# A change to a kernel

A Trainium2 kernel in raw Bass. Each change is traced through the code before it is run; then its result is given, and at the end why.

## The inputs

From the reference program:

~~~python
kernel_name = 'mk_macaron_d1_jaxref_r4_82ab8d'
~~~

The reference program's inputs, by name, type and shape:

~~~text
L0_attn_x: float32 [8, 1024, 256]
L0_attn_w_qkv: float32 [768, 256]
L0_attn_w_gated: float32 [256, 256]
L0_attn_w_proj: float32 [256, 256]
L0_attn_gn_weight: float32 [256]
L0_attn_gn_bias: float32 [256]
L0_ffn_router_w: float32 [256, 8]
L0_ffn_w1: float32 [8, 256, 1024]
L0_ffn_w2: float32 [8, 1024, 256]
L0_ffn_bias: float32 [1, 1, 256]
~~~

## The kernel

This version passes the check below. Parts that the changes do not touch are left out, as marked.

~~~python
import numpy as np
import concourse.bass as bass
from concourse import mybir
from contextlib import ExitStack
DT = mybir.dt
ALU = mybir.AluOpType
ACT = mybir.ActivationFunctionType
AX = mybir.AxisListType
P = 128
B, T, C = 8, 1024, 256
N = B * T
NT = T // P
KC = C // P
H, D = 16, 16
HH = H // KC
HB = P // 2
E, TOPK, FF = 8, 2, 1024
# ... lines 18 to 35 left out
        at += n
    return out, at
# ... lines 38 to 48 stand in the diff
        m = bank_of(kind, b, j)
        nth[m][kind, b, j] = len(nth[m]) + 1 + (B * NT if m == 0 else 0)
    for b in range(-1, B):
        for kind, shift, j in BANK_FILLS:
# ... lines 53 to 55 left out
    for kind, shift, j in DRAIN_FILLS:
        fill(kind, B + shift, j)
    return nth
def macaron_kernel(nc, x_in, w_qkv, w_gated, w_proj, gn_w, gn_b, router_w, w1, w2, f_bias,
# ... lines 60 to 62 left out
    with ctx:
        def sb(name, shape, dt=fp32, mem=ctx):
            return mem.enter_context(nc.sbuf_tensor(name, shape, dt))
        def sems(prefix, names):
# ... lines 67 to 72 stand in the diff
        K_ = {n: cst[:, a:b] for n, (a, b) in at.items()}
        ident, before, causal, headmean = (K_[n] for n in ("ident", "before", "causal", "headmean"))
# ... lines 75 to 97 stand in the diff
        pos = sb("pos", [P, TOPK, NT, E])
        base = sb("base", [P, TOPK, E])
        rank0 = sb("rank0", [P, TOPK, E])
        red = sb("red", [P, 4, NT])
# ... lines 102 to 107 left out
        with ExitStack() as mem:
# ... lines 109 to 122 left out
            wraw = sb("wraw", [P, 10, C], fp32, mem)
        rope = sb("rope", [P, NT, 2, 2 * C])
        xnh, xnl = sb("xnh", [P, KC, T], f32r), sb("xnl", [P, KC, T], f32r)
        qk = sb("qk", [P, 2, 2 * C])
        qkT = sb("qkT", [P, 2, 2 * KC, P])
        qm = sb("qm", [P, 2, KC, 2, P])
# ... lines 129 to 135 stand in the diff
        ygh, ygl = sb("ygh", [P, KC, T], f32r), sb("ygl", [P, KC, T], f32r)
        banks = ctx.enter_context(nc.psum_tensor("bank", [P, 8, 512], fp32))
        bank = [banks[:, i, :] for i in range(8)]
        nth = fill_numbers()
# ... lines 140 to 155 stand in the diff
        def tile_sum(j, t, end):
            if end:
                return bank[2 + 2 * (j % 2) + t][:, 0:C]
# ... lines 159 to 163 left out
        def _(sp):
# ... lines 165 to 259 left out
            def front_load(b):
                if b >= 1:
                    sp.wait_ge(A.xn, b * NT)
                sp.dma_start(xb[:], acc1_t[b, :, :, :]).then_inc(A.x, 16)
            def residual_load(b):
                if b == B - 1:
# ... lines 266 to 278 stand in the diff
                sp.dma_start(rope[:, t, :, :], rope_in[t, :, :, :]).then_inc(S0.rope, 16)
            front_load(1)
            for b in range(B):
                if b >= 2:
                    residual_store(b - 2)
# ... lines 284 to 292 stand in the diff
            residual_store(B - 1)
            ffn(1)
            sp.wait_ge(F[1].add, NG * GT * 16)
        @block.gpsimd
        def _(pool):
# ... lines 298 to 312 left out
            def half_bias(b, j):
                if not 0 <= b < B:
# ... lines 315 to 322 stand in the diff
            for b in range(B):
# ... lines 324 to 416 left out
            def residual_power(b):
                if 0 <= b < B:
                    power(R[1], lnr, b)
# ... lines 420 to 444 left out
            def drain():
# ... lines 446 to 454 stand in the diff
                half_bias(B - 2, 3)
# ... lines 456 to 461 left out
        def _(pe):
# ... lines 463 to 591 left out
            pe.wait_ge(R[0].sm_r, 2 * B + 1)
            pe.wait_ge(S0.wraw, 48)
            for n in range(20):
                j, k = n // KC, n % KC
# ... lines 596 to 602 stand in the diff
                m = bank_of(kind, b, j)
                if nth[m][kind, b, j] > 1:
                    pe.wait_ge(frees[m], nth[m][kind, b, j] - 1)
                return bank[m], fulls[m]
            def split_product(out, x_h, x_l, w_h, w_l, weights_left=False):
                n = 0
                for k in range(KC):
                    for x, w in ((x_h, w_h), (x_h, w_l), (x_l, w_h)):
                        a, c = (w, x) if weights_left else (x, w)
                        last = pe.matmul(out, a(k), c(k), start=(n == 0), stop=(n == 3 * KC - 1))
                        n += 1
                return last
            def w_parts(first, n):
                return (lambda k: wTh[:, k, first:first + n]), (lambda k: wTl[:, k, first:first + n])
            def x_parts(first, n):
                return (lambda k: xnh[:, k, first:first + n]), (lambda k: xnl[:, k, first:first + n])
# ... lines 619 to 627 left out
            def project(n):
# ... lines 629 to 634 left out
                split_product(bank[0][:], *x_parts(i * P, P), *w_parts(W_QK, 2 * C)).then_inc(A.qk, 1)
            def project_values(n):
                if not 0 <= n < B * NT:
                    return
# ... lines 639 to 645 stand in the diff
                m, half = j % 2, j // 2
                pe.wait_ge(A.t_r, nth[2]["front", b, 2 * half + 1])
                o, full = claim("gate", b, j)
                split_product(o[:], *x_parts(half * 512, 512), *w_parts(W_G + m * P, P), True).then_inc(full, 1)
            def turn(n):
# ... lines 651 to 653 left out
                o, full = claim("turn", n // NT, n % NT)
# ... lines 655 to 715 left out
            def head_means(b):
# ... lines 717 to 719 left out
                o, full = claim("means", b, 0)
                pe.matmul(o[:, 0:KC], headmean, gmv[:, :, 0], start=True, stop=True).then_inc(full, 1)
            def head_variances(b):
                if not 0 <= b < B:
                    return
# ... lines 725 to 781 stand in the diff
                pe.wait_ge(R[1].link, b * LINKS + SCAN_LINK)
                o, full = claim("counts", b, 0)
# ... lines 784 to 786 left out
            def sequence(b):
# ... lines 788 to 792 left out
                turn(n + 1)
                memory(n)
# ... lines 795 to 813 stand in the diff
                new_state(n + 2, 1)
# ... lines 815 to 824 left out
                turn(n + 4)
                memory(n + 3)
                new_state(n + 3, 1)
# ... lines 828 to 838 stand in the diff
                new_state(n + 4, 1)
                gate(b, 2)
                new_state(n + 5, 0)
                project(n + 7)
                memory(n + 4)
# ... lines 844 to 867 stand in the diff
                new_state(n + 7, 0)
                project_values(n + 8)
                attend(n + 6)
# ... lines 871 to 901 stand in the diff
            for n in range(WARM):
                pe.transpose(bank[7][:, 0:P], ident, ident)
# ... lines 904 to 909 left out
            pe.wait_ge(A.v_r, len(nth[1]))
            pe.wait_ge(A.t_r, len(nth[2]))
            ffn(1)
        @block.scalar
# ... lines 914 to 922 stand in the diff
                if b >= 1:
                    if j == NT // 2 - 1:
                        act.wait_ge(R[0].sm, b)
# ... lines 926 to 928 left out
            for b in range(B):
                act.wait_ge(R[0].lnnm, b + 1)
                act.wait_ge(R[0].half, b + 1)
                for j in range(NT // 2):
                    for t in range(2 * j, 2 * j + 2):
                        normalise(R[0], ln0[b], xa[:, b, t, :], xa[:, b], t)
# ... lines 935 to 947 stand in the diff
                    for k in range(KC):
                        act.wait_ge(f.xT, xT_value + k)
                        act.activation(xh[j % 2][:, k, :], bank[6 + k][:], ACT.Copy).then_inc(f.xh, 1)
# ... lines 951 to 1007 left out
            def filled(kind, b, j):
                m = bank_of(kind, b, j)
                act.wait_ge(fulls[m], nth[m][kind, b, j])
                return bank[m], frees[m]
# ... lines 1012 to 1018 left out
            def front_evac(b, j):
                if not 0 <= b < B:
                    return
                o, free = filled("front", b, j)
                act.activation(xnh[:, :, 2 * j * P:(2 * j + 2) * P].rearrange("p k (t x) -> p t k x", t=2),
                               o[:].rearrange("p (t k x) -> p t k x", t=2, k=KC), ACT.Copy).then_inc(A.f, 1)
            def values(n):
                if not 0 <= n < B * NT:
                    return
                o, free = filled("values", n // NT, n % NT)
                if n >= 2:
# ... lines 1030 to 1036 stand in the diff
                o, free = filled("turn", n // NT, n % NT)
                if n >= 2:
                    act.wait_ge(A.y, n - 1)
                full = o[:].rearrange("p (m x) -> p m x", x=P)
# ... lines 1041 to 1076 left out
            def last_head_norm(j):
# ... lines 1078 to 1082 left out
                for k in range(KC):
                    act.activation(by_tile(yg[:, k, :])[:, 2 * j:2 * j + 2, :], spaced(yT[:, k, :])[:, 2 * j:2 * j + 2, :], ACT.Identity,
                                   bias=gsm[:, 6, k:k + 1], scale=gsm[:, 4, k:k + 1]).then_inc(A.yg, 1)
# ... lines 1086 to 1089 left out
            def residual_norm(b, j):
                if not 0 <= b < B:
                    return
                if j == 0:
                    act.wait_ge(R[1].lnnm, b + 1)
# ... lines 1095 to 1114 stand in the diff
                values(n + 1)
# ... lines 1116 to 1127 stand in the diff
                values(n + 3)
# ... lines 1129 to 1154 left out
                front_evac(b + 1, 2)
                output(n + 6)
                values(n + 8)
                queries(n + 8)
                residual_norm(b - 1, 0)
                front_evac(b + 1, 3)
# ... lines 1161 to 1194 stand in the diff
            ffn(1)
        @block.vector
        def _(dve):
            def tile_stats(S, ln, x, t):
                dve.bn_stats(ln.st[:, t, :], x[:, t, :]).then_inc(S.lnst, 1)
# ... lines 1200 to 1211 left out
            def norm_shift(S, ln, b):
                dve.wait_ge(S.lnrs, b + 1)
                dve.scalar_tensor_tensor(ln.nm[:], ln.mv[:, 0], -0.5, ln.rs[:], ALU.mult, ALU.mult).then_inc(S.lnnm, 1)
# ... lines 1215 to 1220 left out
                def did(ins):
                    ins.then_inc(S.link, 1)
                    n[0] += 1
# ... lines 1224 to 1227 left out
            def choice_steps(r, b):
                S = R[r]
# ... lines 1230 to 1241 left out
            def second_steps(r, b):
                S = R[r]
# ... lines 1244 to 1253 left out
            def first_choices(b):
                S = R[0]
# ... lines 1256 to 1266 left out
            def residual_choices(b):
                if not 0 <= b < B:
# ... lines 1269 to 1285 stand in the diff
            def places(b, part):
                if not 0 <= b < B:
                    return
                S = R[1]
# ... lines 1290 to 1329 left out
            def first_places(b):
                S = R[0]
# ... lines 1332 to 1363 left out
            def slot_entries(r, b):
                if not 0 <= b < B:
                    return
                S = R[r]
                did, after, n = steps(S, b, PLACE_LINK)
                after(PLACE_LINK)
                did(dve.tensor_scalar(sel[:, 4, :], sel[:, 3, :], float(CAP), None, ALU.is_le))
                did(dve.tensor_tensor(sel[:, 5, :], sel[:, 3, :], sel[:, 0, :], ALU.subtract))
                after(PLACE_LINK + 1)
                did(dve.tensor_scalar(sel[:, 6, :], sel[:, 4, :], -BIG, BIG + SLOTS - 1.0, ALU.mult, ALU.add))
                did(dve.scalar_tensor_tensor(pay[:, b, :, 1], sel[:, 2, :], 0.5, sel[:, 4, :], ALU.mult, ALU.mult))
                after(PLACE_LINK + 4)
                dve.tensor_tensor(idx[:, b], sel[:, 5, :], sel[:, 6, :], ALU.add).then_inc(S.pay, 1)
                dve.wait_ge(S.pay, b + 1)
                assert n[0] == LINKS
            def start_route(r):
                dve.memset(base[:], 0.0).then_inc(S0.base, 1)
                if r == 0:
# ... lines 1382 to 1388 stand in the diff
                dve.wait_ge(X0[b], 16)
                for t in range(NT):
                    tile_stats(R[0], ln0[b], xa[:, b], t)
# ... lines 1392 to 1407 left out
            for b in range(B):
# ... lines 1409 to 1413 left out
                slot_entries(0, b)
# ... lines 1415 to 1423 stand in the diff
                    for k in range(KC):
                        dve.wait_ge(f.xh, xh_value + k)
                        dve.tensor_tensor(xl[j % 2][:, k, :], bank[6 + k][:], xh[j % 2][:, k, :].bitcast(fp32), ALU.subtract).then_inc(f.xl, 1)
# ... lines 1427 to 1469 left out
            def front_stats(b, j):
# ... lines 1471 to 1474 left out
                for t in range(2 * j, 2 * j + 2):
                    tile_stats(A, lnf, xb, t)
            def front_variance(b):
# ... lines 1478 to 1485 stand in the diff
                dve.wait_ge(A.f, b * (NT // 2) + j + 1)
                s = slice(2 * j * P, (2 * j + 2) * P)
                wide_k = lambda a: a.rearrange("p k (t x) -> p t k x", t=2)
                dve.tensor_tensor(wide_k(xnl[:, :, s]), bank[2][:].rearrange("p (t k x) -> p t k x", t=2, k=KC), wide_k(xnh[:, :, s].bitcast(fp32)),
                                  ALU.subtract).then_inc(A.t_r, 1)
# ... lines 1491 to 1512 left out
            def carry(n, blk):
                if not 0 <= n < B * NT:
                    return
                dve.wait_ge(A.st, 2 * n + blk + 1)
                if n >= 3:
                    dve.wait_ge(A.y, n - 2)
                dve.tensor_tensor(state[:, (2 * n + blk) % 8, :, :], bank[7][:, 0:KC * 32].rearrange("p (k x) -> p k x", k=KC),
                                  K_["pairmask"].unsqueeze(1).to_broadcast([P, KC, 32]), ALU.mult).then_inc(A.st_r, 1)
# ... lines 1521 to 1593 left out
            def last_low(j):
                s = slice(2 * j * P, (2 * j + 2) * P)
                dve.wait_ge(A.ygh, (B - 1) * KC + j + 1)
                dve.tensor_tensor(ygl[:, :, s], yg[:, :, s], ygh[:, :, s].bitcast(fp32), ALU.subtract).then_inc(A.ygl, 1)
            def residual(b, j):
                if not 0 <= b < B:
# ... lines 1600 to 1619 stand in the diff
            def residual_shift(b):
# ... lines 1621 to 1634 stand in the diff
                rotate(n + 2)
                carry(n + 1, 0)
# ... lines 1637 to 1644 left out
                carry(n + 2, 0)
# ... lines 1646 to 1652 stand in the diff
                places(b - 2, 0)
# ... lines 1654 to 1663 left out
                rotate(n + 5)
# ... lines 1665 to 1675 stand in the diff
                places(b - 2, 3)
# ... lines 1677 to 1752 stand in the diff
            for b in range(-1, B):
# ... lines 1754 to 1769 stand in the diff
ROW = 16
# ... lines 1771 to 1791 left out
    half = np.arange(0, D, 2, dtype=np.float32)
# ... lines 1793 to 1796 left out
    scale = vec[None, :] ** ((t.astype(np.float64) - T // 2) / 512.0)[:, None]
# ... lines 1798 to 1822 left out
~~~

## The check

Each version is built for the chip and then run in the instruction-level simulator with its race detector on. The run must end, and the outputs must be finite and agree with the reference within bounds. A version can fail by a data race, a semaphore race, a deadlock, NaN or inf, wrong values, a read of memory that it has not written, or a refusal by the build. The simulator fills memory that was never written with NaN and refuses most reads of bytes that still belong to an earlier tile.

## Change 1, to the kernel above

~~~diff
--- before.py
+++ after.py
@@ -38,11 +38,11 @@
 class Names(dict):
     __getattr__ = dict.__getitem__
 def bank_of(kind, b, j):
-    if kind == "gate" or kind in ("out", "residual") and b == B - 1:
+    if kind == "gate" or kind == "out" and b == B - 1:
         return 1 + j % 2
-    if kind in ("logits", "back", "counts") and b >= B - 2:
+    if kind == "counts" and b >= B - 2:
         return 0
-    return 2 if kind in ("turn", "front", "residual") else 1
+    return 2 if kind in ("turn", "front") or kind == "out" and j == 1 else 1
 def fill_numbers():
     nth = {0: {}, 1: {}, 2: {}}
     def fill(kind, b, j):
@@ -67,6 +67,7 @@
             return Names({n: ctx.enter_context(nc.semaphore(f"{prefix}_{n}")) for n in names.split()})
         acc1 = nc.dram_tensor("acc1", [ROWS, C], fp32).ap()
         xn_d = nc.dram_tensor("xn_rows", [ROWS, C], fp32).ap()
+        part_d = nc.dram_tensor("logit_parts", [N, E], fp32).ap()
         slot_d = [nc.dram_tensor(f"slot_table{r}", [SLOTS, ROW], fp32).ap() for r in range(2)]
         at, ncol = const_at()
         cst = sb("cst", [P, ncol])
@@ -75,23 +76,25 @@
         ones = sb("ones", [P, P])
         hbias = sb("hbias", [P, C])
         gnw, gnb = sb("gnw", [P, KC]), sb("gnb", [P, KC])
-        rw, rwide = sb("rw", [P, KC, E]), sb("rwide", [P, KC, 32])
-        wTh, wTl = sb("wTh", [P, KC, 5 * C], f32r), sb("wTl", [P, KC, 5 * C], f32r)
-        W_QK, W_V, W_G, W_P = 0, 2 * C, 3 * C, 4 * C
+        rw, rwc = sb("rw", [P, KC, E]), sb("rwc", [P, KC, E])
+        wTh, wTl = sb("wTh", [P, KC, 5 * C + 2 * E], f32r), sb("wTl", [P, KC, 5 * C + 2 * E], f32r)
+        W_QK, W_V, W_G, W_P = 0, 2 * C, 3 * C + E, 4 * C + E
+        W_VR, W_PR = W_V + C, W_P + C
         zrow = sb("zrow", [P, GT, C])
-        xb = sb("xb", [P, NT, C])
-        xr = sb("xr", [P, NT, C])
+        xb_wide, xr_wide = sb("xb", [P, NT, C + E]), sb("xr", [P, NT, C + E])
+        xb, xr = (a[:].rearrange("p t c -> p (t c)")[:, 0:NT * C].rearrange("p (t c) -> p t c", c=C) for a in (xb_wide, xr_wide))
         xn_r = sb("xn_r", [P, NT, C])
+        part, spread = sb("part", [P, 2, NT, E]), sb("spread", [P, 2, NT])
         xrT = sb("xrT", [P, NT, KC, P])
         vz = sb("vz", [P, 2, H * 2 * D])
         def stats(n, mem=ctx):
             return Names(st=sb(n + "_st", [P, NT, 6], fp32, mem), mv=sb(n + "_mv", [P, 5, NT], fp32, mem),
                          rv=sb(n + "_rv", [P, NT], fp32, mem), rs=sb(n + "_rs", [P, NT], fp32, mem), nm=sb(n + "_nm", [P, NT], fp32, mem))
-        rows_of = lambda b: xb if b == B - 1 else xr
+        rows_of = lambda b: xb_wide if b == B - 1 else xr_wide
         lnf, lnr = stats("lnf"), stats("lnr")
         gst, gmv = sb("gst", [P, KC, NT, 6]), sb("gmv", [P, KC, 2])
         gsm, gdv = sb("gsm", [P, 8, KC]), sb("gdv", [P, KC, 2 * NT])
-        dl, ex, d2 = (sb(n, [P, NT, E]) for n in ("dl", "ex", "d2"))
+        dl, ex, d2, dls = (sb(n, [P, NT, E]) for n in ("dl", "ex", "d2", "dls"))
         key = sb("key", [P, TOPK, NT, E])
         oh = sb("oh", [P, TOPK, NT, E])
         cnt, scn = sb("cnt", [P, TOPK, E, NT]), sb("scn", [P, TOPK, E, NT])
@@ -129,7 +132,6 @@
         aw = sb("aw", [P, 2, 2, 2, KC, 2, HB])
         rt1, rt2 = sb("rt1", [P, 2, 2 * C]), sb("rt2", [P, 2, 2 * C])
         state = sb("state", [P, 8, KC, 32])
-        lg = sb("lg", [P, 2 * P])
         xn_f = sb("xn_f", [P, 4, C])
         gT, yT, yg = sb("gT", [P, KC, T]), sb("yT", [P, KC, T]), sb("yg", [P, KC, T])
         y0 = sb("y0", [P, KC, P])
@@ -140,16 +142,18 @@
         S0 = sems("setup", "const vec hvec rw zero acc_z out_z xn_z slot0 slot1 rope wraw wT wTh wTl bias memset base passed")
         X0 = [ctx.enter_context(nc.semaphore(f"first_x{b}")) for b in range(B)]
         RN = "lnst lnmv lnrv lnrs lnnm xn xnst exp link pay scat scat1 stored half "
-        R = [sems(f"route{r}", RN + ("trp xT xT_r sm sm_r cnt stored1 stored2", "x x_last")[r]) for r in range(2)]
+        R = [sems(f"route{r}", RN + ("trp xT xT_r sm sm_r cnt stored1 stored2", "x x_last scaled")[r]) for r in range(2)]
         F = [sems(f"ffn{r}", "w1raw w2raw w1h w1l w2h w2l tab0 tab1 tab2 tab3 rows0 rows1 rows2 rows3 xe0 xe1 xT xh xl up gelu hh hl down y add")
              for r in range(2)]
-        A = sems("attn", "x lnst lnmv lnrv lnrs lnnm xn qk qk_r v v_r t t_r roped sc aw y y_r st st_r f "
+        A = sems("attn", "part x lnst lnmv lnrv lnrs lnnm xn qk qk_r v v_r t t_r roped sc aw y y_r st st_r f "
                          "gst gst2 gmv gs_r glink grs gaff yg moved gated ygh ygl")
         block = ctx.enter_context(nc.Block())
+        col_of = lambda j: j * P + (E if j * P >= 3 * C else 0)
         tok = lambda a: a[0:N, :].rearrange("(b t p) c -> b p t c", t=NT, p=P)
         acc1_t = tok(acc1)
         wide = lambda a: a[0:N, :].rearrange("(b p t) c -> b p t c", t=NT, p=P)
         x_w, acc1_w, xn_w, out_w = wide(x_in), wide(acc1), wide(xn_d), wide(out)
+        part_t, part_w = tok(part_d), wide(part_d)
         spare = lambda a: a[N:ROWS, :].rearrange("(t p) c -> p t c", p=P)
         spaced = lambda a: a.rearrange("p (q t) -> p t q", t=NT)
         by_tile = lambda a: a.rearrange("p (t q) -> p t q", t=NT)
@@ -266,13 +270,21 @@
                     sp.wait_ge(A.xn, B * NT)
                 elif b >= 1:
                     sp.wait_ge(R[1].stored, b * 16)
-                sp.dma_start(rows_of(b)[:], acc1_w[b, :, :, :]).then_inc(R[1].x_last if b == B - 1 else R[1].x, 16)
+                sp.dma_start(rows_of(b)[:, :, 0:C], acc1_w[b, :, :, :]).then_inc(R[1].x_last if b == B - 1 else R[1].x, 16)
+            def part_store(b):
+                sp.wait_ge(A.v_r, nth[1]["values", b, NT - 1])
+                sp.dma_start(part_t[b, :, :, :], part[:, b % 2]).then_inc(A.part, 16)
+            def part_load(b):
+                sp.wait_ge(A.part, b * 16 + 16)
+                if b >= 1:
+                    sp.wait_ge(R[1].link, (b - 1) * LINKS + EXP_LINK)
+                sp.dma_start(rows_of(b)[:, :, C:C + E], part_w[b, :, :, :]).then_inc(R[1].x_last if b == B - 1 else R[1].x, 16)
             def residual_store(b):
                 sp.wait_ge(R[1].xn, b * NT + NT)
                 sp.dma_start(xn_w[b, :, :, :], xn_r[:]).then_inc(R[1].xnst, 16)
             def output_store(b):
                 sp.wait_ge(R[1].half, (b + 1) * (NT // 2))
-                sp.dma_start(out_w[b, :, :, :], rows_of(b)[:]).then_inc(R[1].stored, 16)
+                sp.dma_start(out_w[b, :, :, :], rows_of(b)[:, :, 0:C]).then_inc(R[1].stored, 16)
             sp.wait_ge(F[0].add, NG * GT * 16)
             front_load(0)
             for t in range(NT):
@@ -284,9 +296,13 @@
                     output_store(b - 2)
                 if b >= 1:
                     residual_load(b - 1)
+                    part_store(b - 1)
+                    part_load(b - 1)
                 if b + 2 < B:
                     front_load(b + 2)
             residual_load(B - 1)
+            part_store(B - 1)
+            part_load(B - 1)
             residual_store(B - 2)
             sp.wait_ge(A.y, B * NT)
             ffn_weights(1)
@@ -315,8 +331,8 @@
                     return
                 pool.wait_ge(R[1].xn, b * NT + 2 * j + 2)
                 two = slice(2 * j, 2 * j + 2)
-                x = rows_of(b)
-                pool.tensor_tensor(x[:, two, :], x[:, two, :], hbias[:].unsqueeze(1).to_broadcast([P, 2, C]), ALU.add).then_inc(R[1].half, 1)
+                x = rows_of(b)[:, two, 0:C]
+                pool.tensor_tensor(x, x, hbias[:].unsqueeze(1).to_broadcast([P, 2, C]), ALU.add).then_inc(R[1].half, 1)
             for b in range(3):
                 power(R[0], ln0[b], b)
             pool.wait_ge(S0.slot0, 16)
@@ -446,9 +462,9 @@
                 head_power(B - 1)
                 for j in range(1, NT // 2):
                     slots(B - 3, j)
-                residual_power(B - 1)
                 for j in range(NT // 2):
                     slots(B - 2, j)
+                residual_power(B - 1)
                 for j in range(NT // 2):
                     slots(B - 1, j)
                 half_bias(B - 2, 2)
@@ -596,7 +612,16 @@
                 if n >= 4:
                     pe.wait_ge(S0.wTl, n - 3)
                 pe.transpose(bank[n % 4][:, 0:P], wraw[:, j, k * P:(k + 1) * P], ident).then_inc(S0.wT, 1)
-            pe.wait_ge(S0.wTl, 20)
+            for k in range(KC):
+                last = pe.matmul(bank[4][:, 0:E], ones[:], rw[:, k, :], start=(k == 0), stop=(k == KC - 1))
+            last.then_inc(S0.wT, 1)
+            pe.wait_ge(S0.bias, 2)
+            for k in range(KC):
+                for j in range(KC):
+                    last = pe.matmul(bank[5][:, k * E:(k + 1) * E], wraw[:, 8 + j, k * P:(k + 1) * P], rwc[:, j, :],
+                                     start=(j == 0), stop=(j == KC - 1))
+            last.then_inc(S0.wT, 1)
+            pe.wait_ge(S0.wTl, 22)
             ffn(0)
             fulls, frees = {0: A.qk, 1: A.v, 2: A.t}, {0: A.qk_r, 1: A.v_r, 2: A.t_r}
             def claim(kind, b, j):
@@ -639,7 +664,7 @@
                 b, i = n // NT, n % NT
                 pe.wait_ge(A.t_r, nth[2]["front", b, i // 2])
                 o, full = claim("values", b, i)
-                split_product(o[:, 0:C], *x_parts(i * P, P), *w_parts(W_V, C)).then_inc(full, 1)
+                split_product(o[:, 0:C + E], *x_parts(i * P, P), *w_parts(W_V, C + E)).then_inc(full, 1)
             def gate(b, j):
                 if not 0 <= b < B:
                     return
@@ -725,57 +750,13 @@
                 pe.wait_ge(A.gs_r, b + 1)
                 o, full = claim("variances", b, 0)
                 pe.matmul(o[:, 0:KC], headmean, gsm[:, 1, :], start=True, stop=True).then_inc(full, 1)
-            def out_pair(b, j):
-                if not 0 <= b < B:
-                    return
-                pe.wait_ge(A.ygl, b * KC + (j + 1 if b == B - 1 else KC))
+            def out_tile(b, j):
+                if not 0 <= b < B:
+                    return
+                pe.wait_ge(A.ygl, b * KC + (j // 2 + 1 if b == B - 1 else KC))
                 o, full = claim("out", b, j)
-                for t in range(2):
-                    s = slice((2 * j + t) * P, (2 * j + t + 1) * P)
-                    last = split_product(o[:, t * C:(t + 1) * C], lambda k: ygh[:, k, s], lambda k: ygl[:, k, s], *w_parts(W_P, C))
-                last.then_inc(full, 1)
-            def residual_pair(b, j):
-                if not 0 <= b < B:
-                    return
-                pe.wait_ge(R[1].xn, b * NT + 2 * j + 2)
-                o, full = claim("residual", b, j)
-                for t in range(2):
-                    for k in range(KC):
-                        last = pe.transpose(o[:, (t * KC + k) * P:(t * KC + k + 1) * P], xn_r[:, 2 * j + t, k * P:(k + 1) * P], ident)
-                last.then_inc(full, 1)
-            def logits(b):
-                if not 0 <= b < B:
-                    return
-                for j in (NT // 2 - 2, NT // 2 - 1):
-                    m = bank_of("residual", b, j)
-                    pe.wait_ge(frees[m], nth[m]["residual", b, j])
-                if b == 0:
-                    pe.wait_ge(S0.base, 6)
-                o, full = claim("logits", b, 0)
-                for k in range(KC):
-                    for g in range(4):
-                        last = pe.matmul(o[g * 32:(g + 1) * 32, 0:2 * P], rwide[:, k, :], xrT[:, 2 * g:2 * g + 2, k, :],
-                                         start=(k == 0), stop=(k == KC - 1), skip_group_check=True)
-                last.then_inc(full, 1)
-            def last_logits():
-                z = B - 1
-                o, full = claim("logits", z, 0)
-                for gs in (range(3), range(3, 4)):
-                    for g in gs:
-                        m = bank_of("residual", z, g)
-                        pe.wait_ge(frees[m], nth[m]["residual", z, g])
-                    for k in range(KC):
-                        for g in gs:
-                            last = pe.matmul(o[g * 32:(g + 1) * 32, 0:2 * P], rwide[:, k, :], xrT[:, 2 * g:2 * g + 2, k, :],
-                                             start=(k == 0), stop=(k == KC - 1), skip_group_check=True)
-                last.then_inc(full, 1)
-            def logits_back(b):
-                if not 0 <= b < B:
-                    return
-                o, full = claim("back", b, 0)
-                for j in range(2):
-                    last = pe.transpose(o[:, j * P:(j + 1) * P], lg[:, j * P:(j + 1) * P], ident)
-                last.then_inc(full, 1)
+                s = slice(j * P, (j + 1) * P)
+                split_product(o[:, 0:C + E], lambda k: ygh[:, k, s], lambda k: ygl[:, k, s], *w_parts(W_P, C + E)).then_inc(full, 1)
             def counts(b):
                 if not 0 <= b < B:
                     return
@@ -795,19 +776,15 @@
                 new_state(n + 1, 0)
                 head_means(b - 1)
                 attend(n)
-                residual_pair(b - 2, 2)
                 scores(n + 1, 0)
                 new_state(n + 1, 1)
                 head_variances(b - 1)
-                residual_pair(b - 2, 3)
                 project(n + 3)
                 project_values(n + 2)
                 turn(n + 2)
                 scores(n + 1, 1)
                 new_state(n + 2, 0)
-                logits(b - 2)
                 memory(n + 1)
-                logits_back(b - 2)
                 scores(n + 2, 0)
                 project(n + 4)
                 attend(n + 1)
@@ -828,11 +805,12 @@
                 scores(n + 3, 1)
                 project_values(n + 4)
                 gate(b, 1)
-                out_pair(b - 1, 0)
+                out_tile(b - 1, 0)
                 scores(n + 4, 0)
                 attend(n + 3)
                 new_state(n + 4, 0)
                 scores(n + 4, 1)
+                out_tile(b - 1, 1)
                 project(n + 6)
                 project_values(n + 5)
                 turn(n + 5)
@@ -844,24 +822,26 @@
                 front_pair(b + 1, 0)
                 new_state(n + 5, 1)
                 attend(n + 4)
+                out_tile(b - 1, 2)
                 scores(n + 5, 0)
-                out_pair(b - 1, 1)
+                out_tile(b - 1, 3)
                 turn(n + 6)
                 memory(n + 5)
                 scores(n + 5, 1)
                 project_values(n + 6)
                 gate(b, 3)
-                out_pair(b - 1, 2)
+                out_tile(b - 1, 4)
                 attend(n + 5)
                 front_pair(b + 1, 1)
                 project_values(n + 7)
                 new_state(n + 6, 0)
                 scores(n + 6, 0)
-                out_pair(b - 1, 3)
+                out_tile(b - 1, 5)
                 turn(n + 7)
                 new_state(n + 6, 1)
                 scores(n + 6, 1)
                 project(n + 8)
+                out_tile(b - 1, 6)
                 front_pair(b + 1, 2)
                 memory(n + 6)
                 scores(n + 7, 0)
@@ -871,31 +851,20 @@
                 new_state(n + 7, 1)
                 turn(n + 8)
                 scores(n + 7, 1)
+                out_tile(b - 1, 7)
                 new_state(n + 8, 0)
                 project(n + 9)
                 front_pair(b + 1, 3)
                 memory(n + 7)
                 attend(n + 7)
-                residual_pair(b - 1, 0)
                 new_state(n + 8, 1)
-                residual_pair(b - 1, 1)
             def drain():
                 a, z = B - 2, B - 1
                 head_means(z)
-                residual_pair(a, 2)
                 head_variances(z)
-                residual_pair(a, 3)
-                logits(a)
-                logits_back(a)
-                for j in range(NT // 2):
-                    out_pair(z, j)
-                residual_pair(z, 0)
-                residual_pair(z, 1)
                 counts(a)
-                residual_pair(z, 2)
-                residual_pair(z, 3)
-                last_logits()
-                logits_back(z)
+                for j in range(NT):
+                    out_tile(z, j)
                 counts(z)
             pe.wait_ge(F[0].y, NG * GT)
             pe.wait_ge(A.x, 16)
@@ -914,9 +883,9 @@
         def _(act):
             def normalise(S, ln, dst, src, t):
                 act.activation(dst, src[:, t, :], ACT.Identity, bias=ln.nm[:, t:t + 1], scale=ln.rs[:, t:t + 1]).then_inc(S.xn, 1)
-            def exponents(S, b):
-                act.wait_ge(S.link, b * LINKS + EXP_LINK)
-                act.activation(ex[:], dl[:], ACT.Exp).then_inc(S.exp, 1)
+            def first_exponents(b):
+                act.wait_ge(R[0].link, b * LINKS + EXP_LINK)
+                act.activation(ex[:], dl[:], ACT.Exp).then_inc(R[0].exp, 1)
             def first_evac(b, j):
                 n = b * (NT // 2) + j
                 act.wait_ge(R[0].trp, n + 1)
@@ -935,13 +904,13 @@
                     if j >= 1:
                         first_evac(b, j - 1)
                 if b >= 1:
-                    exponents(R[0], b - 1)
+                    first_exponents(b - 1)
                 first_evac(b, NT // 2 - 1)
-            exponents(R[0], B - 1)
+            first_exponents(B - 1)
             for n in range(20):
                 j, k = n // KC, n % KC
                 act.wait_ge(S0.wT, n + 1)
-                act.activation(wTh[:, k, j * P:(j + 1) * P], bank[n % 4][:, 0:P], ACT.Copy).then_inc(S0.wTh, 1)
+                act.activation(wTh[:, k, col_of(j):col_of(j) + P], bank[n % 4][:, 0:P], ACT.Copy).then_inc(S0.wTh, 1)
             def ffn(r):
                 f = F[r]
                 def split_x(j, xT_value):
@@ -1030,7 +999,13 @@
                     act.wait_ge(A.y, n - 1)
                     act.wait_ge(A.st, 2 * (n - 2) + 2)
                 dst = vz[:, n % 2, :].rearrange("p (m a y) -> p m a y", a=4, y=D)[:, :, 0:4:3, :]
-                act.activation(dst, o[:, 0:C].rearrange("p (m a y) -> p m a y", a=2, y=D), ACT.Copy).then_inc(free, 1)
+                b, i = n // NT, n % NT
+                if i == 0:
+                    act.wait_ge(A.lnnm, b + 1)
+                    if b >= 2:
+                        act.wait_ge(A.part, (b - 1) * 16)
+                act.activation(dst, o[:, 0:C].rearrange("p (m a y) -> p m a y", a=2, y=D), ACT.Copy)
+                act.activation(part[:, b % 2, i, :], o[:, C:C + E], ACT.Copy, scale=spread[:, b % 2, i:i + 1]).then_inc(free, 1)
             def queries(n):
                 if not 0 <= n < B * NT:
                     return
@@ -1095,20 +1070,11 @@
                     if b >= 1:
                         act.wait_ge(R[1].xnst, b * 16)
                 for t in range(2 * j, 2 * j + 2):
-                    normalise(R[1], lnr, xn_r[:, t, :], rows_of(b), t)
-            def residual_evac(b, j):
-                if not 0 <= b < B:
-                    return
-                o, free = filled("residual", b, j)
-                act.activation(xrT[:, 2 * j:2 * j + 2, :, :].rearrange("p t k x -> p (t k x)"), o[:], ACT.Copy).then_inc(free, 1)
-            def logits_copy(b):
-                if not 0 <= b < B:
-                    return
-                o, free = filled("logits", b, 0)
-                act.activation(lg[:], o[:, 0:2 * P], ACT.Copy).then_inc(free, 1)
+                    normalise(R[1], lnr, xn_r[:, t, :], rows_of(b)[:, :, 0:C], t)
             def choice_exponents(b):
                 if 0 <= b < B:
-                    exponents(R[1], b)
+                    act.wait_ge(R[1].scaled, 2 * b + 2)
+                    act.activation(ex[:], dls[:], ACT.Exp).then_inc(R[1].exp, 1)
             def sequence(b):
                 n = b * NT
                 output(n - 1)
@@ -1116,12 +1082,9 @@
                 residual_norm(b - 2, 2)
                 queries(n + 1)
                 residual_norm(b - 2, 3)
-                residual_evac(b - 2, 2)
                 output(n)
-                residual_evac(b - 2, 3)
                 values(n + 2)
                 queries(n + 2)
-                logits_copy(b - 2)
                 head_norm(b - 1, 0)
                 head_norm(b - 1, 1)
                 output(n + 1)
@@ -1161,34 +1124,24 @@
                 residual_norm(b - 1, 1)
                 if b == B - 1:
                     output(n + 7)
-                residual_evac(b - 1, 0)
-                residual_evac(b - 1, 1)
             def drain():
                 a, z = B - 2, B - 1
                 residual_norm(a, 2)
                 residual_norm(a, 3)
-                residual_evac(a, 2)
-                residual_evac(a, 3)
+                choice_exponents(a)
                 last_head_norm(0)
                 last_head_norm(1)
                 last_high(0)
-                logits_copy(a)
                 last_head_norm(2)
                 last_high(1)
                 last_head_norm(3)
                 last_high(2)
                 last_high(3)
-                choice_exponents(a)
                 residual_norm(z, 0)
+                choice_exponents(z)
                 residual_norm(z, 1)
-                residual_evac(z, 0)
                 residual_norm(z, 2)
-                residual_evac(z, 1)
                 residual_norm(z, 3)
-                residual_evac(z, 2)
-                residual_evac(z, 3)
-                logits_copy(z)
-                choice_exponents(z)
             for b in range(-1, B):
                 sequence(b)
             drain()
@@ -1269,17 +1222,23 @@
                     return
                 S = R[1]
                 did, after, n = steps(S, b, 0)
-                grid = lambda a: a.rearrange("p (g j) e -> p j g e", j=2)
-                m = bank_of("back", b, 0)
-                logit = bank[m][:, 0:2 * P].rearrange("p (j g e) -> p j g e", j=2, g=4)[:, :, :, 0:E]
-                dve.wait_ge(fulls[m], nth[m]["back", b, 0])
-                did(dve.tensor_reduce(red[:, 0, :].rearrange("p (g j) -> p j g", j=2), logit, AX.X, ALU.max))
+                for j in (NT - 1, NT - 2 if b == B - 1 else 1):
+                    m = bank_of("out", b, j)
+                    dve.wait_ge(frees[m], nth[m]["out", b, j])
+                logit = rows_of(b)[:, :, C:C + E]
+                did(dve.tensor_reduce(red[:, 0, :], logit, AX.X, ALU.max))
                 after(1)
-                dve.tensor_tensor(grid(dl[:]), logit, red[:, 0, :].rearrange("p (g j) -> p j g", j=2).unsqueeze(3).to_broadcast([P, 2, 4, E]), ALU.subtract)\
-                    .then_inc(frees[m], 1)
-                dve.wait_ge(frees[m], nth[m]["back", b, 0])
-                did(dve.tensor_scalar(dl[:], dl[:], -87.0, None, ALU.max))
+                did(dve.tensor_tensor(dl[:], logit, over_e(red[:, 0, :]), ALU.subtract))
                 assert n[0] == EXP_LINK
+            def exponent_scale(b):
+                if not 0 <= b < B:
+                    return
+                S = R[1]
+                dve.wait_ge(S.lnrs, b + 1)
+                dve.wait_ge(S.link, b * LINKS + EXP_LINK)
+                dve.tensor_tensor(dls[:], dl[:], over_e(lnr.rs[:]), ALU.mult).then_inc(S.scaled, 1)
+                dve.wait_ge(S.scaled, 2 * b + 1)
+                dve.tensor_scalar(dls[:], dls[:], -87.0, None, ALU.max).then_inc(S.scaled, 1)
             def choice_part(b, part):
                 if 0 <= b < B:
                     (choice_steps, second_steps)[part](1, b)
@@ -1382,7 +1341,7 @@
                     dve.memset(pay_rows[:, :, 2 * RT:], 0.0).then_inc(S0.base, 1)
                     for k in range(TOPK):
                         dve.tensor_copy(pay[:, :, k * NT:(k + 1) * NT, 0].bitcast(u32), K_["ids"].rearrange("p (b t) -> p b t", b=B)).then_inc(S0.base, 1)
-                dve.wait_ge(S0.base, (4, 7)[r])
+                dve.wait_ge(S0.base, (4, 5)[r])
                 if r == 0:
                     dve.sem_inc(R[r].sm_r, 1)
             def first_stats(b):
@@ -1415,9 +1374,20 @@
             dve.wait_ge(S0.vec, 64)
             for n in range(20):
                 j, k = n // KC, n % KC
-                w = slice(j * P, (j + 1) * P)
+                w = slice(col_of(j), col_of(j) + P)
                 dve.wait_ge(S0.wTh, n + 1)
                 dve.tensor_tensor(wTl[:, k, w], bank[n % 4][:, 0:P], wTh[:, k, w].bitcast(fp32), ALU.subtract).then_inc(S0.wTl, 1)
+            dve.wait_ge(S0.wT, 21)
+            dve.scalar_tensor_tensor(rwc[:], bank[4][:, 0:E].unsqueeze(1).to_broadcast([P, KC, E]), -1.0 / C, rw[:], ALU.mult, ALU.add).then_inc(S0.bias, 1)
+            dve.wait_ge(S0.bias, 2)
+            dve.tensor_copy(wTh[:, :, W_VR:W_VR + E], rwc[:]).then_inc(S0.bias, 1)
+            dve.wait_ge(S0.bias, 3)
+            dve.tensor_tensor(wTl[:, :, W_VR:W_VR + E], rwc[:], wTh[:, :, W_VR:W_VR + E].bitcast(fp32), ALU.subtract).then_inc(S0.wTl, 1)
+            dve.wait_ge(S0.wT, 22)
+            mixed = bank[5][:, 0:KC * E].rearrange("p (k e) -> p k e", k=KC)
+            dve.tensor_copy(wTh[:, :, W_PR:W_PR + E], mixed).then_inc(S0.bias, 1)
+            dve.wait_ge(S0.bias, 4)
+            dve.tensor_tensor(wTl[:, :, W_PR:W_PR + E], mixed, wTh[:, :, W_PR:W_PR + E].bitcast(fp32), ALU.subtract).then_inc(S0.wTl, 1)
             def ffn(r):
                 f = F[r]
                 def split_x(j, xh_value):
@@ -1478,8 +1448,13 @@
                 if 0 <= b < B:
                     norm_stats(A, lnf, b)
             def front_shift(b):
-                if 0 <= b < B:
-                    norm_shift(A, lnf, b)
+                if not 0 <= b < B:
+                    return
+                if b >= 2:
+                    dve.wait_ge(A.v_r, nth[1]["values", b - 2, NT - 1])
+                dve.wait_ge(A.lnrs, b + 1)
+                dve.tensor_tensor(spread[:, b % 2, :], lnf.rv[:], lnf.rs[:], ALU.mult)
+                norm_shift(A, lnf, b)
             def front_low(b, j):
                 if not 0 <= b < B:
                     return
@@ -1600,20 +1575,18 @@
                     return
                 if j == 0:
                     if b == B - 1:
-                        dve.wait_ge(R[1].x_last, 16)
+                        dve.wait_ge(R[1].x_last, 32)
                     else:
-                        dve.wait_ge(R[1].x, b * 16 + 16)
+                        dve.wait_ge(R[1].x, b * 32 + 32)
                 m = bank_of("out", b, j)
                 dve.wait_ge(fulls[m], nth[m]["out", b, j])
-                two = rows_of(b)[:, 2 * j:2 * j + 2, :].rearrange("p t c -> p (t c)")
-                dve.tensor_tensor(two, two, bank[m][:], ALU.add).then_inc(frees[m], 1)
+                dve.tensor_tensor(rows_of(b)[:, j, :], rows_of(b)[:, j, :], bank[m][:, 0:C + E], ALU.add).then_inc(frees[m], 1)
             def residual_stats(b, j):
                 if not 0 <= b < B:
                     return
                 m = bank_of("out", b, j)
                 dve.wait_ge(frees[m], nth[m]["out", b, j])
-                for t in range(2 * j, 2 * j + 2):
-                    tile_stats(R[1], lnr, rows_of(b), t)
+                tile_stats(R[1], lnr, rows_of(b)[:, :, 0:C], j)
             def residual_variance(b):
                 if 0 <= b < B:
                     norm_stats(R[1], lnr, b)
@@ -1621,14 +1594,12 @@
                 if 0 <= b < B:
                     norm_shift(R[1], lnr, b)
             def start_residual():
-                dve.memset(rwide[:], 0.0).then_inc(S0.base, 1)
-                dve.wait_ge(S0.base, 5)
-                dve.tensor_copy(rwide[:, :, 0:E], rw[:]).then_inc(S0.base, 1)
                 start_route(1)
             def sequence(b):
                 n = b * NT
                 mask(n, 0)
                 channel_stats(n - 1)
+                residual_choices(b - 2)
                 front_stats(b + 1, 0)
                 channels(b - 1)
                 mask(n, 1)
@@ -1646,7 +1617,7 @@
                 channel_stats(n)
                 affine(b - 1)
                 front_stats(b + 1, 3)
-                residual_choices(b - 2)
+                exponent_scale(b - 2)
                 mask(n + 2, 0)
                 choice_part(b - 2, 0)
                 choice_part(b - 2, 1)
@@ -1665,11 +1636,12 @@
                 carry(n + 3, 1)
                 mask(n + 3, 1)
                 front_variance(b + 1)
+                residual(b - 1, 0)
                 mask(n + 4, 0)
                 places(b - 2, 2)
                 carry(n + 4, 0)
-                residual(b - 1, 0)
                 mask(n + 4, 1)
+                residual(b - 1, 1)
                 rotate(n + 6)
                 front_shift(b + 1)
                 carry(n + 4, 1)
@@ -1677,76 +1649,96 @@
                 places(b - 2, 4)
                 carry(n + 5, 0)
                 rotate(n + 7)
+                residual(b - 1, 2)
                 slot_entries(1, b - 2)
+                residual_stats(b - 1, 0)
                 front_low(b + 1, 0)
+                carry(n + 5, 1)
                 mask(n + 5, 0)
-                residual(b - 1, 1)
-                residual_stats(b - 1, 0)
+                residual(b - 1, 3)
+                residual_stats(b - 1, 1)
+                residual_stats(b - 1, 2)
                 channel_stats(n + 1)
                 channel_stats(n + 2)
-                carry(n + 5, 1)
                 mask(n + 5, 1)
-                residual_stats(b - 1, 1)
+                residual(b - 1, 4)
+                residual_stats(b - 1, 3)
                 channel_stats(n + 3)
-                residual(b - 1, 2)
-                residual_stats(b - 1, 2)
                 channel_stats(n + 4)
                 front_low(b + 1, 1)
+                residual_stats(b - 1, 4)
                 carry(n + 6, 0)
                 mask(n + 6, 0)
-                residual(b - 1, 3)
-                residual_stats(b - 1, 3)
+                residual(b - 1, 5)
+                residual_stats(b - 1, 5)
+                carry(n + 6, 1)
                 mask(n + 6, 1)
-                carry(n + 6, 1)
                 rotate(n + 8)
-                residual_variance(b - 1)
+                residual(b - 1, 6)
+                residual_stats(b - 1, 6)
+                front_low(b + 1, 2)
                 carry(n + 7, 0)
-                front_low(b + 1, 2)
                 mask(n + 7, 0)
                 carry(n + 7, 1)
                 channel_stats(n + 5)
                 mask(n + 7, 1)
-                residual_shift(b - 1)
+                residual(b - 1, 7)
+                residual_stats(b - 1, 7)
                 carry(n + 8, 0)
+                residual_variance(b - 1)
                 rotate(n + 9)
                 front_low(b + 1, 3)
                 channel_stats(n + 6)
+                residual_shift(b - 1)
                 carry(n + 8, 1)
             def drain():
                 a, z = B - 2, B - 1
+                residual_choices(a)
+                choice_part(a, 0)
+                exponent_scale(a)
+                choice_part(a, 1)
+                places(a, 0)
                 channel_stats(B * NT - 1)
                 channels(z)
                 about_head(z)
+                places(a, 1)
+                places(a, 2)
                 head_variance(z)
+                places(a, 3)
+                places(a, 4)
                 affine(z)
+                slot_entries(1, a)
                 last_gating(0)
                 last_gating(1)
                 last_low(0)
                 last_gating(2)
                 last_low(1)
                 residual(z, 0)
-                residual_stats(z, 0)
+                residual(z, 1)
                 last_gating(3)
                 last_low(2)
-                residual(z, 1)
+                residual(z, 2)
+                residual(z, 3)
+                last_low(3)
+                residual_stats(z, 0)
                 residual_stats(z, 1)
-                last_low(3)
-                residual(z, 2)
+                residual(z, 4)
+                residual(z, 5)
                 residual_stats(z, 2)
-                residual(z, 3)
                 residual_stats(z, 3)
-                residual_variance(z)
-                residual_choices(a)
-                choice_part(a, 0)
-                residual_shift(z)
-                choice_part(a, 1)
-                for part in range(5):
-                    places(a, part)
-                slot_entries(1, a)
+                residual(z, 6)
+                residual(z, 7)
                 residual_choices(z)
                 choice_part(z, 0)
                 choice_part(z, 1)
-                for part in range(5):
+                places(z, 0)
+                for j in range(4, NT):
+                    residual_stats(z, j)
+                residual_variance(z)
+                places(z, 1)
+                residual_shift(z)
+                exponent_scale(z)
+                for part in range(2, 5):
                     places(z, part)
                 slot_entries(1, z)
             start_residual()
@@ -1754,16 +1746,13 @@
                 sequence(b)
             drain()
             ffn(1)
-BANK_FILLS = (("values", 0, 1), ("turn", 0, 1), ("means", -1, 0), ("residual", -2, 2), ("variances", -1, 0),
-              ("residual", -2, 3), ("values", 0, 2), ("turn", 0, 2), ("logits", -2, 0), ("back", -2, 0),
+BANK_FILLS = (("values", 0, 1), ("turn", 0, 1), ("means", -1, 0), ("variances", -1, 0), ("values", 0, 2), ("turn", 0, 2),
               ("values", 0, 3), ("turn", 0, 3), ("counts", -2, 0), ("gate", 0, 0), ("turn", 0, 4), ("values", 0, 4),
-              ("gate", 0, 1), ("out", -1, 0), ("values", 0, 5), ("turn", 0, 5), ("gate", 0, 2), ("front", 1, 0),
-              ("out", -1, 1), ("turn", 0, 6), ("values", 0, 6), ("gate", 0, 3), ("out", -1, 2), ("front", 1, 1),
-              ("values", 0, 7), ("out", -1, 3), ("turn", 0, 7), ("front", 1, 2), ("values", 0, 8), ("turn", 0, 8),
-              ("front", 1, 3), ("residual", -1, 0), ("residual", -1, 1))
-DRAIN_FILLS = (("means", -1, 0), ("residual", -2, 2), ("variances", -1, 0), ("residual", -2, 3), ("logits", -2, 0), ("back", -2, 0),
-               ("out", -1, 0), ("out", -1, 1), ("out", -1, 2), ("out", -1, 3), ("residual", -1, 0), ("residual", -1, 1),
-               ("counts", -2, 0), ("residual", -1, 2), ("residual", -1, 3), ("logits", -1, 0), ("back", -1, 0), ("counts", -1, 0))
+              ("gate", 0, 1), ("out", -1, 0), ("out", -1, 1), ("values", 0, 5), ("turn", 0, 5), ("gate", 0, 2), ("out", -1, 2),
+              ("front", 1, 0), ("out", -1, 3), ("turn", 0, 6), ("values", 0, 6), ("gate", 0, 3), ("out", -1, 4), ("front", 1, 1),
+              ("values", 0, 7), ("out", -1, 5), ("turn", 0, 7), ("out", -1, 6), ("front", 1, 2), ("values", 0, 8), ("turn", 0, 8),
+              ("out", -1, 7), ("front", 1, 3))
+DRAIN_FILLS = (("means", -1, 0), ("variances", -1, 0), ("counts", -2, 0)) + tuple(("out", -1, j) for j in range(NT)) + (("counts", -1, 0),)
 EXP_LINK, MID_LINK, OH_LINK, SCAN_LINK, PLACE_LINK, LINKS = 2, 7, 11, 13, 22, 26
 GLINKS = 8
 WARM = 27
~~~

### Trace

1. Hunks in order.
- `bank_of`: "residual", "logits" and "back" go; out j=1 moves to bank 2 for early b; counts use bank 0 for the last two b.
- Buffers: `part_d`, `rwc`, `part`, `spread`, `dls`, `xb_wide`/`xr_wide` of width C+E; `wTh`/`wTl` gain 2E columns; `rwide` and `lg` go.
- Semaphores: `R[1].scaled`, `A.part`; also `col_of`, `part_t`, `part_w`.
- SP: `part_store`, `part_load`.
- Pool: `half_bias` sliced to 0:C; `residual_power(B - 1)` moved behind `slots(B - 2, j)`.
- PE: two setup products in banks 4 and 5, S0.wT to 22; values and out of C+E columns; `out_tile` per tile; residual, logits and back blocks removed.
- ACT: `part` written in `values`; evacuations removed; `choice_exponents` waits on `scaled`.
- DVE: `rwc` setup, `spread`, per-tile `residual`, `residual_choices` at the top of `sequence`, new `exponent_scale`, `residual_variance` and `residual_shift` moved later.
- Fill tables rewritten.

2. Weight columns. `W_VR` = 3C = 768 and `W_G` = 776; `col_of(6)` = 776, `W_P` = 1032, `W_PR` = 1288, end 1296 = 5C + 2E. `w_parts(W_V, C + E)` covers 512..776 and `w_parts(W_P, C + E)` covers 1032..1296. No column is left without a writer: the transposes fill the old 1280, and the `W_VR` and `W_PR` writes fill the other 16.

3. Setup products. Bank 4 receives `ones.T @ rw` summed over k, the column sum on each partition. `scalar_tensor_tensor` reads one PSUM tensor (bank 4) and one SBUF tensor, so the rule of one PSUM tensor input in the Trainium skill's PSUM page holds. In bank 5 the k=0 group ends before the k=1 group starts; a second start clears only bits, not data. DVE reads after wT 21 and 22. `ffn(0)` follows `pe.wait_ge(S0.wTl, 22)`, which both subtractions feed. Who brings S0.bias to 1 is in left-out lines.

4. Is the 264-wide output legal? 264 fp32 are 1056 bytes, under a 2 KiB bank. `residual` adds `bank[m][:, 0:C + E]` to `rows_of(b)[:, j, :]`, also 264 wide, with one PSUM input.

5. Are the partial logits in the right token order? `values` tile i holds tokens i*128+p, stored through `part_t` (b t p) and loaded through `part_w` (b p t), the layout of `acc1_w`. They match. Reuse of `part`: for b=2, `act.wait_ge(A.part, 16)` means that store 0 landed. Reuse of the xr logits: `part_load(1)` waits link 0*26+2, after both reads in `residual_choices(0)`. R[1].x gets 16+16 per b, and `dve.wait_ge(R[1].x, b * 32 + 32)` asks the full sum, so a mix of the two DMAs cannot pass it early.

6. Do PE claims follow the fill table? Bank 1, middle part: values 4, out 0, values 5, gate 2, out 2, out 3, values 6, out 4, values 7, out 5, out 6, values 8, out 7. Printed PE calls give the same. Bank 2: gate 1, out 1, turn 5, front 0, turn 6, gate 3, front 1, turn 7, front 2, turn 8, front 3, likewise the same. The table lists out 2 before front 0 while PE issues front 0 first, but these are different banks, so the numbers agree.

7. Can the new `values` wait stall? `values(n + 8)` in sequence b has batch b+1, so it needs A.lnnm b+2 (`front_shift(b + 1)`, earlier on DVE) and A.part b*16, `part_store(b - 1)`, issued in SP's iteration b. That store's own wait is for values of batch b-1, already past. `part_load(b - 1)` waits for `residual_choices(b - 2)`, at the top of DVE's sequence b. These resolve.

8. The moved DVE calls at the tail of `sequence(b)`. Before: `mask(n + 7, 1)`, `residual_shift(b - 1)`, `carry(n + 8, 0)`, `rotate(n + 9)`, `front_low(b + 1, 3)`. After: `residual(b - 1, 7)`, `residual_stats(b - 1, 7)`, `carry(n + 8, 0)`, `residual_variance(b - 1)`, `rotate(n + 9)`, `front_low(b + 1, 3)`, `channel_stats(n + 6)`, `residual_shift(b - 1)`. So the shift now stands behind `front_low(b + 1, 3)`. Does ACT need the shift before it feeds that `front_low`?

ACT's tail is printed and lies between hunks, unchanged: `values(n + 8)`, `queries(n + 8)`, `residual_norm(b - 1, 0)`, `front_evac(b + 1, 3)`, `residual_norm(b - 1, 1)`. With j == 0, `residual_norm` does `act.wait_ge(R[1].lnnm, b + 1)` on its own b.

Numbers.
- b = -1: the residual calls return; ACT runs `front_evac(0, 3)`, no block.
- b = 0: `residual_norm(-1, 0)` and `residual_shift(-1)` return at once; `front_evac(1, 3)` brings A.f to 8, and `front_low(1, 3)` passes.
- b = 1: ACT reaches `residual_norm(0, 0)` and waits R[1].lnnm >= 1. That increment comes from `norm_shift(R[1], lnr, 0)`, called by `residual_shift(0)`. DVE first reaches `front_low(2, 3)`, which does `dve.wait_ge(A.f, 2 * 4 + 3 + 1)`, that is 12. A.f goes up only in `front_evac`, once per call; the twelfth is `front_evac(2, 3)`, which stands on ACT right behind `residual_norm(0, 0)`.

DVE waits for ACT's next instruction while ACT waits for DVE's. Both queues are in order (the Trainium skill's tensor engine page: ACT and DVE are strict FIFO), so neither can step over its wait. R[1] and A are separate families, so no `lnnm` of A can meet the wait. At b = 1 neither guard returns: 0 <= 0 and 2 < 8.

9. Could the run fail earlier? Through sequence 0 the new accesses include `values` with `part` and `spread`. `spread` carries no increment of its own, but the following `scalar_tensor_tensor` on the same queue increments A.lnnm, and ACT waits for it. The first write to `vz` likewise precedes the counted `part` write on ACT. Neither shows an unordered access.

10. The drain: `choice_part(z, 1)` and two `places` come before `exponent_scale(z)`; where DVE waits for R[1].exp is left out. It is reached only after the block of step 8.

11. Weighing. The cycle of step 8 holds on every schedule in sequence 1 and needs only printed lines. The S0.bias start count and the drain order rest on unseen lines and rank below. SBUF growth is small, with `rwide` and `lg` gone. The forecast is a hang in sequence 1: ACT at `residual_norm(0, 0)`, DVE at `front_low(2, 3)`.

Verdict before the run: it deadlocks (chance of passing: 3 in 100).

### Result

The version deadlocked.

~~~text
DeadlockException: Deadlock detected!
simulate(): machine quiescent with 49 timeline(s) still parked — deadlock:
  core 0 I-18094: parked on SemWait { wait: SyncWait { sync_type: semaphore, id: 153, ant_name: Some("route1_lnnm"), wait_mode: sem_ge_imm, wait_value: Some(1), wait_reg: None }, receive_overhead_ns: 8 }
  core 0 I-1976: parked on SemWait { wait: SyncWait { sync_type: semaphore, id: 154, ant_name: Some("route1_xn"), wait_mode: sem_ge_imm, wait_value: Some(2), wait_reg: None }, receive_overhead_ns: 35 }
  core 0 I-21632: parked on SemWait { wait: SyncWait { sync_type: semaphore, id: 239, ant_name: Some("attn_f"), wait_mode: sem_ge_imm, wait_value: Some(12), wait_reg: None }, receive_overhead_ns: 7 }
[cut]
~~~

## Trying a fix

Step 8 found this fault. `route1_lnnm` at 1 is ACT's `residual_norm(0, 0)`; `attn_f` at 12 is DVE's `front_low(2, 3)`. `route1_xn` at 2 is Pool's `half_bias(0, 0)`, a follower. The message is cut. A repair must issue `residual_shift` before that `front_low`.

~~~diff
--- before.py
+++ after.py
@@ -1688,7 +1688,7 @@
                 residual_variance(b - 1)
                 rotate(n + 9)
+                residual_shift(b - 1)
                 front_low(b + 1, 3)
                 channel_stats(n + 6)
-                residual_shift(b - 1)
                 carry(n + 8, 1)
             def drain():
~~~

DVE had already passed `rotate(n + 9)` when it parked, so it now reaches `residual_shift(0)`, which raises `lnnm`; ACT then runs on to `front_evac(2, 3)`. Pool at `half_bias(0, 0)` has likely passed the power for `lnrs`. No count or space changes. Later sequences and the drain first run the `part` loads, `exponent_scale` and the new logits, where a race or wrong values may still be hidden; the printed waits there look sound. Chance of passing: 75 in 100.

The patched version passed the check.

The run confirms that the patched order ends and passes the check; it was not run on a chip. The patch cures the cycle and gives up only the shift's later place. "A repair must issue `residual_shift` before that `front_low`" is too strong: an order on ACT that frees `front_evac` from the shift also breaks it. Pool's passed power was a guess at left-out lines. The run bears it out: Pool's order is unchanged, and a power behind `half_bias(0, 0)` would have hung the patched version too. The first `part` load precedes the hang: `residual(0, 0)` waits R[1].x at 32.

## Why change 1 failed

Two in-order queues stop for good when each waits for an increment that stands behind the other's wait. The rule comes from the code's order and from the strict FIFO queues of ACT and DVE that step 8 cites. The Trainium skill's page on debugging hangs lists unsatisfiable waits as a cause, so a chip would hang too (not run). Before the change, `residual_shift(b - 1)` stood ahead of `front_low(b + 1, 3)`, which protected both waits.

The trace in hindsight. Step 8 decided it, and its recount holds. Only its phrase that DVE waits for ACT's "next instruction" and ACT for DVE's is inexact: the two normalisations of `residual_norm(0, 0)` stand before `front_evac(2, 3)`, and the subtraction of `front_low(2, 3)` and `channel_stats(n + 6)` stand before `residual_shift(0)`.

The recounts of the columns (776, 1032, 1288, 1296), of 1056 bytes, of the A.part value 16 and of the bank orders also hold.

Step 3, on the start count of S0.bias, and step 10, on the wait for R[1].exp, rested on left-out lines. The trace named no second fault there, only these doubts. The patched version keeps both places and differs only in where `residual_shift(b - 1)` stands, so the simulator accepts them; for a chip that settles nothing.

To carry over. When a call that increments a semaphore is moved later on one in-order queue, list the waits it now stands behind. For each, check that its increment is not issued on another queue behind a wait for the moved call, directly or through further queues. Start with the first batch where neither guard returns.
